# LayerNorm variance and scale broadcast rebuilt on quadrant matmuls, with the depthwise-convolution taps redistributed between engines

A Trainium2 kernel in raw Bass, reviewed for correctness before it was run.

## The reference

~~~python
import numpy as np
import jax
import jax.numpy as jnp
def _softmax(x, axis=-1):
    return jax.nn.softmax(x, axis=axis)
def _gelu(x):
    return jax.nn.gelu(x, approximate=True)
def _silu(x):
    return jax.nn.silu(x)
def _sigmoid(x):
    return jax.nn.sigmoid(x)
def _layernorm(x, axis=-1, eps=1e-05):
    m = jnp.mean(x, axis=axis, keepdims=True)
    v = jnp.var(x, axis=axis, keepdims=True)
    return (x - m) / jnp.sqrt(v + eps)
def _scatter_add(tgt, idx, src, axis=0):
    return tgt.at[idx].add(src)
def _segment_sum(src, seg, n):
    return jax.ops.segment_sum(src, seg, n)
kernel_name = 'mk_conv_preact_d2_conv_nchw256_r2_3f93f1'
def setup_inputs(seed: int=0):
    np.random.seed(seed)
    _w = jnp.asarray
    def _rec_inputs():
        import jax
        import jax.numpy as jnp
        _gk = jax.random.key(seed)
        x = -0.0005207 + 1.001 * jax.random.normal(jax.random.fold_in(_gk, 1), (2, 128, 32, 32), jnp.float32)
        return x
    x = _rec_inputs()
    def _L0_conv_setup():
        import jax, jax.numpy as jnp
        import numpy as np
        CHANNELS = 128
        HEADS = 8
        HEAD_DIM = CHANNELS // HEADS
        SCALE = HEAD_DIM ** (-0.5)
        key = jax.random.key(seed)
        ks = jax.random.split(key, 9)
        x = jax.random.normal(ks[0], (2, CHANNELS, 32, 32), dtype=jnp.float32)
        def w(k):
            bound = 1.0 / np.sqrt(HEAD_DIM)
            return jax.random.uniform(k, (HEADS, HEAD_DIM, HEAD_DIM), dtype=jnp.float32, minval=-bound, maxval=bound)
        def b(k):
            bound = 1.0 / np.sqrt(HEAD_DIM)
            return jax.random.uniform(k, (HEADS, HEAD_DIM), dtype=jnp.float32, minval=-bound, maxval=bound)
        return {'x': x, 'Wq': w(ks[1]), 'bq': b(ks[2]), 'Wk': w(ks[3]), 'bk': b(ks[4]), 'Wv': w(ks[5]), 'bv': b(ks[6]), 'Wp': w(ks[7]), 'bp': b(ks[8])}
    _L0_conv_all = _L0_conv_setup()
    _L0_conv_in = {k: v for k, v in _L0_conv_all.items() if k in ('Wq', 'bq', 'Wk', 'bk', 'Wv', 'bv', 'Wp', 'bp')}
    del _L0_conv_all
    def _L1_conv_setup():
        import jax, jax.numpy as jnp
        import numpy as np
        from jax import lax
        B, DIM, H, W = (32, 128, 56, 56)
        HID = 4 * DIM
        EPS = 1e-06
        key = jax.random.key(seed)
        ks = jax.random.split(key, 8)
        x = jax.random.normal(ks[0], (B, DIM, H, W), dtype=jnp.float32)
        conv_w = jax.random.normal(ks[1], (DIM, 1, 7, 7), dtype=jnp.float32) * 0.05
        conv_b = jax.random.normal(ks[2], (DIM,), dtype=jnp.float32) * 0.01
        ln_g = jnp.ones((DIM,), dtype=jnp.float32)
        ln_b = jnp.zeros((DIM,), dtype=jnp.float32)
        w1 = jax.random.normal(ks[3], (DIM, HID), dtype=jnp.float32) * (1.0 / np.sqrt(DIM))
        b1 = jax.random.normal(ks[4], (HID,), dtype=jnp.float32) * 0.01
        w2 = jax.random.normal(ks[5], (HID, DIM), dtype=jnp.float32) * (1.0 / np.sqrt(HID))
        b2 = jax.random.normal(ks[6], (DIM,), dtype=jnp.float32) * 0.01
        return {'x': x, 'conv_w': conv_w, 'conv_b': conv_b, 'ln_g': ln_g, 'ln_b': ln_b, 'w1': w1, 'b1': b1, 'w2': w2, 'b2': b2}
    _L1_conv_all = _L1_conv_setup()
    _L1_conv_in = {k: v for k, v in _L1_conv_all.items() if k in ('conv_w', 'conv_b', 'ln_g', 'ln_b', 'w1', 'b1', 'w2', 'b2')}
    del _L1_conv_all
    return {'x': x, 'L0_conv_Wq': _L0_conv_in['Wq'], 'L0_conv_bq': _L0_conv_in['bq'], 'L0_conv_Wk': _L0_conv_in['Wk'], 'L0_conv_bk': _L0_conv_in['bk'], 'L0_conv_Wv': _L0_conv_in['Wv'], 'L0_conv_bv': _L0_conv_in['bv'], 'L0_conv_Wp': _L0_conv_in['Wp'], 'L0_conv_bp': _L0_conv_in['bp'], 'L1_conv_conv_w': _L1_conv_in['conv_w'], 'L1_conv_conv_b': _L1_conv_in['conv_b'], 'L1_conv_ln_g': _L1_conv_in['ln_g'], 'L1_conv_ln_b': _L1_conv_in['ln_b'], 'L1_conv_w1': _L1_conv_in['w1'], 'L1_conv_b1': _L1_conv_in['b1'], 'L1_conv_w2': _L1_conv_in['w2'], 'L1_conv_b2': _L1_conv_in['b2']}
def reference(x, L0_conv_Wq, L0_conv_bq, L0_conv_Wk, L0_conv_bk, L0_conv_Wv, L0_conv_bv, L0_conv_Wp, L0_conv_bp, L1_conv_conv_w, L1_conv_conv_b, L1_conv_ln_g, L1_conv_ln_b, L1_conv_w1, L1_conv_b1, L1_conv_w2, L1_conv_b2):
    import jax
    import jax.numpy as jnp
    def _L0_conv_ref(x, Wq, bq, Wk, bk, Wv, bv, Wp, bp):
        import jax, jax.numpy as jnp
        import numpy as np
        CHANNELS = 128
        HEADS = 8
        HEAD_DIM = CHANNELS // HEADS
        SCALE = HEAD_DIM ** (-0.5)
        b_, c, h, w = x.shape
        n = h * w
        xh = x.reshape(b_, HEADS, HEAD_DIM, n)
        proj = lambda W, bias, t: jnp.einsum('god,bgdn->bgon', W, t) + bias[None, :, :, None]
        q = proj(Wq, bq, xh)
        k = proj(Wk, bk, xh)
        v = proj(Wv, bv, xh)
        attn = jnp.einsum('bgdi,bgdj->bgij', q, k) * SCALE
        attn = jax.nn.softmax(attn, axis=-1)
        out = jnp.einsum('bgij,bgdj->bgdi', attn, v)
        out = proj(Wp, bp, out)
        return out.reshape(b_, c, h, w)
    def _L1_conv_ref(x, conv_w, conv_b, ln_g, ln_b, w1, b1, w2, b2):
        import jax, jax.numpy as jnp
        import numpy as np
        from jax import lax
        B, DIM, H, W = (32, 128, 56, 56)
        HID = 4 * DIM
        EPS = 1e-06
        dim = x.shape[1]
        y = lax.conv_general_dilated(x, conv_w, window_strides=(1, 1), padding=((3, 3), (3, 3)), dimension_numbers=('NCHW', 'OIHW', 'NCHW'), feature_group_count=dim)
        y = y + conv_b[None, :, None, None]
        y = jnp.transpose(y, (0, 2, 3, 1))
        mu = jnp.mean(y, axis=-1, keepdims=True)
        var = jnp.mean(jnp.square(y - mu), axis=-1, keepdims=True)
        y = (y - mu) * lax.rsqrt(var + EPS) * ln_g + ln_b
        h = jax.nn.gelu(jnp.einsum('bhwc,cf->bhwf', y, w1) + b1, approximate=False)
        y = jnp.einsum('bhwf,fc->bhwc', h, w2) + b2
        return jnp.transpose(y, (0, 3, 1, 2))
    def _gn(v, G=32, eps=1e-05):
        B_, C_, H_, W_ = v.shape
        g = v.reshape(B_, G, C_ // G, H_, W_)
        m = jnp.mean(g, axis=(2, 3, 4), keepdims=True)
        s = jnp.var(g, axis=(2, 3, 4), keepdims=True)
        return ((g - m) / jnp.sqrt(s + eps)).reshape(v.shape)
    def _ln_c(v, eps=1e-06):
        m = jnp.mean(v, axis=1, keepdims=True)
        s = jnp.var(v, axis=1, keepdims=True)
        return (v - m) / jnp.sqrt(s + eps)
    def _ln_t(v, eps=1e-05):
        m = jnp.mean(v, axis=-1, keepdims=True)
        s = jnp.var(v, axis=-1, keepdims=True)
        return (v - m) / jnp.sqrt(s + eps)
    def _to_tokens(v):
        B_, C_, H_, W_ = v.shape
        return v.reshape(B_, C_, H_ * W_).transpose(0, 2, 1)
    def _from_tokens(t, like):
        B_, C_, H_, W_ = like.shape
        return t.transpose(0, 2, 1).reshape(B_, C_, H_, W_)
    x = x + _L0_conv_ref(_gn(x), L0_conv_Wq, L0_conv_bq, L0_conv_Wk, L0_conv_bk, L0_conv_Wv, L0_conv_bv, L0_conv_Wp, L0_conv_bp)
    x = x + _L1_conv_ref(_gn(x), L1_conv_conv_w, L1_conv_conv_b, L1_conv_ln_g, L1_conv_ln_b, L1_conv_w1, L1_conv_b1, L1_conv_w2, L1_conv_b2)
    return x
_drawn_inputs = setup_inputs
def setup_inputs(seed=0):
    import zlib
    import numpy as np
    out = dict(_drawn_inputs(seed))
    spreads = {'L1_conv_ln_g': (1.0, 0.2), 'L1_conv_ln_b': (0.0, 0.1)}
    factors = {'L0_conv_bq': 8.0,
     'L0_conv_bk': 8.0,
     'L1_conv_conv_b': 3.369,
     'L1_conv_b1': 8.0,
     'L1_conv_b2': 6.578}
    for name, (base, spread) in spreads.items():
        noise = np.random.default_rng([zlib.crc32(name.encode()), seed]).standard_normal(out[name].shape)
        drawn = base * np.exp(spread * noise) if base else spread * noise
        out[name] = jnp.asarray(drawn.astype(out[name].dtype))
    for name, factor in factors.items():
        out[name] = (out[name] * factor).astype(out[name].dtype)
    return out
~~~

## The kernel before

This version passed the check below.

Parts that the change does not touch are left out, as marked.

~~~python
from contextlib import ExitStack
import concourse.bass as bass
from concourse import mybir
F32 = mybir.dt.float32
BF16 = mybir.dt.bfloat16
ACT = mybir.ActivationFunctionType
ALU = mybir.AluOpType
AX = mybir.AxisListType
P = 128
B = 2
HEADS, D = 8, 16
SIDE = 32
N = SIDE * SIDE
T = B * HEADS
NT = N // P
HALF = N // 2
PARTS = 3
STACK = 6 * D
ROWS = STACK + PARTS
Q_ORDER = (0, 1, 2, 0, 1, 0)
K_ORDER = (0, 0, 0, 1, 1, 2)
SCALE = float(D) ** -0.5
VW = 32
PR = 4
KS = 7
PAD = KS // 2
WIDE = SIDE + 2 * PAD
PADDED = WIDE * WIDE
SHIFTS = 4
CG = P // SHIFTS
GROUPS = P // CG
SPAN = 2
TAPS = GROUPS * KS * SPAN
HID = 4 * P
FC = HID // P
PE_ROWS = (4, 4)
DVE_TAPS = (12, 12)
POOL_TAPS = tuple(KS * KS - KS * PE_ROWS[b] - DVE_TAPS[b] for b in range(B))
PIECES = ((0, 0, N), (1, 0, HALF), (1, HALF, N))
TOP = SIDE // 2 + PAD
GN_EPS = 1e-5
LN_EPS = 1e-6
(C_WQ, C_WK, C_WV, C_WP, C_ID, C_CENTRE, C_GROUP, C_MEAN, C_ONES, C_MASK) = range(0, 10 * P, P)
C_TAPS = C_MASK + CG
C_CONV = C_TAPS + TAPS
C_COLS = C_CONV + KS * KS
(V_BQ, V_BK, V_BP, V_CB, V_G, V_B, V_B2, V_B1) = range(C_COLS, C_COLS + 8)
C_END = V_B1 + FC
FINISH = HEADS + 1
OT_AT = 128
LAG = 3
def maxima_plan():
    tiles = [(s, i) for s in range(T) for i in range(NT)]
    first = [tiles.pop(0) for _ in range(2 * NT - LAG)]
    counts = [[1] * NT for _ in range(T)]
    counts[FINISH] = [1] * LAG + [0, 0, 1, 2, 1]
    for t in range(FINISH + 1, FINISH + 5):
        counts[t][NT - 1] = 2
    return first, [[[tiles.pop(0) for _ in range(n) if tiles] for n in head] for head in counts]
def turned(t):
    return LAG + 3 if t == FINISH + 1 else LAG + 2
def build(nc, x, wpack, bvrow, ones3, w1, w2, out):
    parts_dram = nc.dram_tensor("parts_dram", (2, B, PARTS, HEADS, D, N), BF16, kind="Internal").ap()
    pad_dram = nc.dram_tensor("pad_dram", (B, P, PADDED + SHIFTS), F32, kind="Internal").ap()
    first_tiles, plan = maxima_plan()
    with ExitStack() as ctx:
        def sb(name, shape, dt=F32):
            return ctx.enter_context(nc.sbuf_tensor(name, shape, dt))
        def sem(name):
            return ctx.enter_context(nc.semaphore(name))
# ... lines 71 to 77 left out
        ks = sb("ks", [P, T * N], BF16)
        va = sb("va", [P, T * NT * VW])
        pr = sb("pr", [P, PR, N])
        mx = sb("mx", [P, 2, NT])
        mres = sb("mres", [P, 2, NT])
        mlast = sb("mlast", [P, 2, NT])
        mparts = sb("mparts", [P, 2, PARTS * NT], BF16)
        mrows = sb("mrows", [PARTS * NT, 2, P], BF16)
        idb = sb("idb", [P, P], BF16)
        u = sb("u", [P, 2, 2 * P])
        rden = sb("rden", [P, 2, 4, 2])
        ot = sb("ot", [P, NT, T * D])
        oc = sb("oc", [P, B, N])
        x1 = xs
        xpad = sb("xpad", [P, PADDED + SHIFTS])
        xr = sb("xr", [P, GROUPS, PADDED + SHIFTS])
        wt = sb("wt", [P, TAPS, CG])
        gn_tiles = [[sb(f"gn{k}_{n}", [P, m]) for n, m in (("stats", 12), ("chan", 2), ("dev", 1), ("spread", 1), ("vareps", 1), ("rstd", 1), ("mean", 1))]
                    for k in range(2 * B)]
        vareps = sb("vareps", [P, len(PIECES), NT])
        rstd = sb("rstd", [P, len(PIECES), NT])
        zeros = sb("zeros", [P, NT])
        power = sb("power", [P, NT])
        loaded = sb("loaded", [P, 1])
        warm = sb("warm", [P, HALF], BF16)
        b1s = sb("b1s", [P, FC])
        w1s = sb("w1s", [P, HID])
        w1g = sb("w1g", [P, HID])
        w2s = sb("w2s", [P, FC, P])
        ps = ctx.enter_context(nc.psum_tensor("ps", [P, 8, HALF], F32))
        sm = [ps[:, 2 * i:2 * i + 2, :].rearrange("p a n -> p (a n)") for i in range(2)]
        st = [ps[:, 4 + i, :] for i in range(2)]
        pv = ps[:, 6, :]
        mi = ps[:, 7, :]
        mt = mi[0:PARTS * NT, 0:P // 2].bitcast(BF16)
        otp = mi[:, OT_AT:OT_AT + 2 * P].rearrange("p (k q v) -> p q k v", q=4, v=VW)
        spare = qs[:, 0:HEADS * N].bitcast(F32)
        acc = [spare[:, b * N:(b + 1) * N] for b in range(B)]
        acc_pool = spare[:, 2 * N:3 * N]
        product = spare[:, 3 * N:4 * N]
        y = [rest[:, b, :] for b in range(B)]
        whole = part[:, :, :, :].rearrange("p i n c -> p (i n c)").bitcast(F32)
        yc = [whole[:, b * N:(b + 1) * N] for b in range(B)]
        sq = y
        yn = xn
        diag = whole[:, B * N:(B + 1) * N]
        hid = [ks[:, 0:HEADS * N].bitcast(F32).rearrange("p (f n) -> p f n", f=FC), pr]
        fin = [oc[:, b, :] for b in range(B)]
        lower = ps[:, 4:6, :].rearrange("p a n -> p (a n)")
        conv_out = sm[0]
        centred = sm[1]
        mlp_out = lower
        def var_out(k):
            return sm[0][:, 0:NT] if k == 0 else pv[:, NT * k:NT * k + tiles(k)]
        def scale_out(k):
            return sm[1] if k == 0 else mi
        def tiles(k):
            return (PIECES[k][2] - PIECES[k][1]) // P
        ident = w[:, C_ID:C_ID + P]
        centre = w[:, C_CENTRE:C_CENTRE + P]
        group = w[:, C_GROUP:C_GROUP + P]
        ones = w[:, C_ONES:C_ONES + P]
        spreadm = ones
        def vec(c, n=1):
            return w[:, c:c + n]
        def image(tile):
            return tile.rearrange("p (a c) -> p a c", c=SIDE)
        def window(k, tap):
            _, lo, hi = PIECES[k]
            dy, dx = tap // KS, tap % KS
            return xpad[:, 0:PADDED].rearrange("p (a c) -> p a c", c=WIDE)[
                :, lo // SIDE + dy:hi // SIDE + dy, dx:dx + SIDE]
        def weight(tap):
            return w[:, C_CONV + tap:C_CONV + tap + 1]
        made = {}
        def S(name, b=None):
            full = name if b is None else f"{name}_{b}"
            if full not in made:
                made[full] = sem(full)
            return made[full]
        s_ready = sem("s_ready")
        max_done = sem("max_done")
# ... lines 160 to 171 left out
        def later(t, n):
            return not isinstance(t, int) or t >= n
        def gn_stats(v, n, source, arrived):
            stats, chan, _, _, _, _, _ = gn_tiles[n]
            for c in range(2):
                v.wait_ge(*arrived(c))
                nc.vector.bn_stats(stats[:, 6 * c:6 * c + 6],
                                   source[:, c * HALF:(c + 1) * HALF]).then_inc(S("gn_stats"), 1)
            v.wait_ge(S("gn_stats"), 2 * n + 2)
            nc.vector.bn_aggr(chan[:, :], stats[:, :]).then_inc(S("gn_chan"), 1)
        def gn_spread(v, n):
            _, chan, dev, spread, _, _, mean = gn_tiles[n]
            v.wait_ge(S("gn_mean"), n + 1)
            v.wait_ge(S("gn_chan"), n + 1)
            nc.vector.tensor_copy(mean[:, :], mi[:, 2 * n:2 * n + 1]).then_inc(S("gn_mean2"), 1)
            v.wait_ge(S("gn_mean2"), n + 1)
            nc.vector.tensor_tensor(dev[:, :], chan[:, 0:1], mean[:, :], ALU.subtract).then_inc(S("gn_dev"), 1)
            v.wait_ge(S("gn_dev"), n + 1)
            nc.vector.scalar_tensor_tensor(out=spread[:, :], in0=dev[:, :], scalar=dev[:, 0:1], in1=chan[:, 1:2],
                                           op0=ALU.mult, op1=ALU.add).then_inc(S("gn_spread"), 1)
        def gn_vareps(v, n):
            v.wait_ge(S("gn_var"), n + 1)
            nc.vector.tensor_scalar(gn_tiles[n][4][:, :], mi[:, 2 * n + 1:2 * n + 2], GN_EPS, None, ALU.add)\
                .then_inc(S("gn_ve"), 1)
        def gn_apply(v, n, source, dest, done):
            rs, mean = gn_tiles[n][5:7]
            v.wait_ge(S("gn_rstd"), n + 1)
            if len(dest.shape) == 2:
                nc.vector.tensor_scalar(dest, source, mean[:, 0:1], rs[:, 0:1],
                                        ALU.subtract, ALU.mult).then_inc(done, 1)
            else:
                for c in range(2):
                    rows = slice(c * SIDE // 2, (c + 1) * SIDE // 2)
                    nc.vector.tensor_scalar(dest[:, rows, :], image(source)[:, rows, :], mean[:, 0:1], rs[:, 0:1],
                                            ALU.subtract, ALU.mult).then_inc(done, 1)
        def gn_pe_mean(t, n):
            t.wait_ge(S("gn_chan"), n + 1)
# ... lines 209 to 214 left out
        def gn_pool(g, n):
            ve, rs = gn_tiles[n][4:6]
            g.wait_ge(S("gn_ve"), n + 1)
            nc.gpsimd.tensor_tensor(rs[:, :], ve[:, :], power[:, 0:1], ALU.pow).then_inc(S("gn_rstd"), 1)
        @block.sync
        def _(sp):
# ... lines 221 to 285 left out
            for k, (b, lo, hi) in enumerate(PIECES):
                sp.wait_ge(S("fin", k), 1)
                sp.dma_start(out[b][:, lo:hi], fin[b][:, lo:hi]).then_inc(S("out"), 16)
            sp.wait_ge(S("out"), 16 * len(PIECES))
        @block.gpsimd
        def _(g):
            nc.gpsimd.memset(power[:, :], -0.5).then_inc(S("power"), 1)
            nc.gpsimd.memset(zeros[:, :], 0.0).then_inc(S("power"), 1)
            nc.gpsimd.memset(warm[:, :], 0.0).then_inc(S("warm"), 1)
            nc.gpsimd.memset(va[:, :], 0.0).then_inc(S("va0"), 1)
            g.wait_ge(S("va0"), 1)
            nc.gpsimd.memset(va[:, :].rearrange("p (t v) -> p t v", v=VW)[:, :, D:D + 1], 1.0).then_inc(S("va0"), 1)
            g.wait_ge(S("power"), 2)
            g.wait_ge(S("w"), 16)
            nc.gpsimd.tensor_copy(idb[:, :], ident).then_inc(S("idb"), 1)
            gn_pool(g, 0)
            gn_pool(g, 1)
            nc.gpsimd.memset(xpad[:, :], 0.0).then_inc(S("xpad0"), 1)
            nc.gpsimd.tensor_tensor(
                wt[:, :, :], w[:, C_TAPS:C_CONV].rearrange("p (m a) -> p m a", a=1).broadcast_to([P, TAPS, CG]),
                w[:, C_MASK:C_MASK + CG].rearrange("p (a c) -> p a c", a=1).broadcast_to([P, TAPS, CG]),
                ALU.mult).then_inc(S("wt"), 1)
            def split_max(s, r):
                if later(s, 2):
                    g.wait_ge(mt_ready, s - 1)
                g.wait_ge(max_done, NT * s + NT)
                hi, mid, lo = (mparts[:, r, n * NT:(n + 1) * NT] for n in range(PARTS))
                nc.gpsimd.tensor_tensor(hi, zeros[:, :], mx[:, r, :], ALU.subtract).then_inc(m_step, 1)
                g.wait_ge(m_step, 5 * s + 1)
                nc.gpsimd.tensor_tensor(mres[:, r, :], mx[:, r, :], hi, ALU.add).then_inc(m_step, 1)
                g.wait_ge(m_step, 5 * s + 2)
                nc.gpsimd.tensor_tensor(mid, zeros[:, :], mres[:, r, :], ALU.subtract).then_inc(m_step, 1)
                g.wait_ge(m_step, 5 * s + 3)
                nc.gpsimd.tensor_tensor(mlast[:, r, :], mres[:, r, :], mid, ALU.add).then_inc(m_step, 1)
                g.wait_ge(m_step, 5 * s + 4)
                nc.gpsimd.tensor_tensor(lo, zeros[:, :], mlast[:, r, :], ALU.subtract).then_inc(m_step, 1)
            split_max(0, 0)
            split_max(1, 1)
            def conv_taps(lo, hi):
                for k in range(lo, min(hi, POOL_TAPS[0])):
                    tap = KS * PE_ROWS[0] + DVE_TAPS[0] + k
                    if k == 0:
                        g.wait_ge(S("xpad", 0), 2)
                        nc.gpsimd.tensor_scalar(image(acc_pool), window(0, tap), weight(tap), 0.0, ALU.mult, ALU.add)\
                            .then_inc(S("pool_tap", 0), 1)
                    else:
                        g.wait_ge(S("pool_tap", 0), k)
                        nc.gpsimd.tensor_scalar(image(product), window(0, tap), weight(tap), 0.0, ALU.mult, ALU.add)\
                            .then_inc(S("pool_product"), 1)
                        g.wait_ge(S("pool_product"), k)
                        nc.gpsimd.tensor_tensor(acc_pool, acc_pool, product, ALU.add).then_inc(S("pool_tap", 0), 1)
            def add_products(h, lo, hi):
                for k in range(max(lo, 1), min(hi, POOL_TAPS[1])):
                    m = (POOL_TAPS[1] - 1) * h + k - 1
                    g.wait_ge(S("act_product"), POOL_TAPS[1] * h + k + 1)
                    if m:
                        g.wait_ge(S("pool_tap", 1), m)
                    half = acc_pool[:, h * HALF:(h + 1) * HALF]
                    nc.gpsimd.tensor_tensor(half, half, product[:, m % 2 * HALF:(m % 2 + 1) * HALF], ALU.add)\
                        .then_inc(S("pool_tap", 1), 1)
            def ln_pow(k):
                g.wait_ge(S("ln_ve", k), 1)
                nc.gpsimd.tensor_tensor(rstd[:, k, 0:tiles(k)], vareps[:, k, 0:tiles(k)], power[:, 0:tiles(k)],
                                        ALU.pow).then_inc(S("ln_rstd", k), 1)
            with g.Fori(1, (FINISH + 1) // 2 + 1) as pair:
                split_max(2 * pair, 0)
                split_max(2 * pair + 1, 1)
            gn_pool(g, B)
            split_max(FINISH + 3, 0)
            conv_taps(0, 2)
            for s in range(FINISH + 4, T):
                split_max(s, s % 2)
                conv_taps(3 * (s - FINISH - 4) + 2, 3 * (s - FINISH - 4) + 5)
            conv_taps(3 * (T - FINISH - 4) + 2, POOL_TAPS[0])
            ln_pow(0)
            gn_pool(g, B + 1)
            add_products(0, 0, POOL_TAPS[1])
            add_products(1, 0, 4)
            ln_pow(1)
            add_products(1, 4, POOL_TAPS[1])
            ln_pow(2)
        @block.scalar
        def _(a):
            a.wait_ge(S("power"), 2)
            nc.scalar.activation(loaded[:, :], zeros[:, 0:1], ACT.Exp).then_inc(S("loaded"), 1)
            a.wait_ge(S("w"), 16)
            a.wait_ge(S("va0"), 2)
            for b in range(B):
                for i in range(2):
                    a.wait_ge(S(f"proj{i}", b), 1)
                    if b:
                        a.wait_ge(S(f"sent{i}0", b - 1), 16)
                    nc.scalar.activation(part[:, i, 0, :], sm[i], ACT.Identity, bias=vec(V_BQ + i)).then_inc(S(f"part{i}0", b), 1)
                    if b:
                        a.wait_ge(S(f"part{i}2", b - 1), 1)
# ... lines 381 to 395 left out
            def copy_u(t, r):
                a.wait_ge(pv_done, NT * t + NT)
                if later(t, 2):
                    a.wait_ge(ot_ready, t - 1)
                nc.scalar.activation(u[:, r, :], pv[:, 0:2 * P], ACT.Copy).then_inc(u_ready, 1)
            def head(t, r, turn=LAG + 2, also={}):
                for j in range(NT):
                    for c in range(2):
# ... lines 404 to 406 left out
                        nc.scalar.activation(pr[:, j % PR, c * HALF:(c + 1) * HALF], st[c], ACT.Exp,
                                             scale=SCALE).then_inc(exp_done, 1)
                    if j == 0 and later(t, 1):
                        copy_u(t - 1, 1 - r)
# ... lines 411 to 414 left out
            def copy_oc():
                a.wait_ge(S("ot_T", 0), 1)
                nc.scalar.activation(oc[:, 0, :], sm[0], ACT.Copy).then_inc(S("oc", 0), 1)
            copy_max(0, 0)
            head(0, 0)
# ... lines 420 to 425 left out
            def ln_square(k):
                b, lo, hi = PIECES[k]
                a.wait_ge(S("centred", k), 1)
                nc.scalar.activation(sq[b][:, lo:hi], centred[:, lo:hi], ACT.Square).then_inc(S("sq", k), 1)
                nc.scalar.activation(yc[b][:, lo:hi], centred[:, lo:hi], ACT.Copy).then_inc(S("yc", k), 1)
            def gelus(k, first=0, end=FC):
# ... lines 432 to 454 left out
            a.wait_ge(S("ot_T", 1), 1)
            nc.scalar.activation(oc[:, 1, 0:HALF], lower[:, 0:HALF], ACT.Copy).then_inc(S("oc", 1), 1)
            gelus(0)
            products(0, 0, POOL_TAPS[1])
# ... lines 459 to 466 left out
        def _(v):
# ... lines 468 to 478 left out
            def split_mid(b, i):
                v.wait_ge(S(f"rest{i}", b), 1)
                if b:
                    v.wait_ge(S(f"sent{i}1", b - 1), 16)
                nc.vector.tensor_copy(part[:, i, 1, :], rest[:, i, :]).then_inc(S(f"part{i}1", b), 1)
            def split_low(b, i):
                v.wait_ge(S(f"part{i}1", b), 1)
# ... lines 486 to 507 left out
            def maxima(s, r, i):
                v.wait_ge(s_ready, NT * s + (i + 1))
                if i == 0 and later(s, 2):
                    v.wait_ge(m_step, 5 * s - 5)
                nc.vector.tensor_reduce(mx[:, r, i:i + 1], sm[i % 2], AX.X, ALU.max).then_inc(max_done, 1)
            def normalise(t, r):
                v.wait_ge(ot_ready, t + 1)
                nc.vector.reciprocal(rden[:, r, :, :], otp[:, :, :, D]).then_inc(rd_ready, 1)
                v.wait_ge(rd_ready, t + 1)
                nc.vector.tensor_tensor(
                    ot[:, :, bass.ds(t * D, D)].rearrange("p (q k) d -> p q k d", k=2),
                    otp[:, :, :, 0:D],
                    rden[:, r, :, :].rearrange("p q (k a) -> p q k a", a=1).broadcast_to([P, 4, 2, D]), ALU.mult).then_inc(ot_done, 1)
            def head(t, r, also={}):
                for i in range(NT):
# ... lines 523 to 533 left out
            def residual():
                v.wait_ge(S("projp", 0), 1)
                nc.vector.scalar_tensor_tensor(out=x1[:, 0, :], in0=sm[1], scalar=vec(V_BP), in1=xs[:, 0, :],
                                               op0=ALU.add, op1=ALU.add).then_inc(S("x1", 0), 1)
            inner = xpad[:, 0:PADDED].rearrange("p (a c) -> p a c", c=WIDE)[:, PAD:PAD + SIDE, PAD:PAD + SIDE]
            def conv_taps(k, lo, hi=None):
                b, first, end = PIECES[k]
                before = DVE_TAPS[b] * (k - b)
                sums = image(acc[b][:, first:end])
                for n in range(lo, DVE_TAPS[b] if hi is None else min(hi, DVE_TAPS[b])):
                    tap = KS * PE_ROWS[b] + n
                    if n == 0:
                        v.wait_ge(S("xpad", b), 2)
                        if b == 0:
                            v.wait_ge(st_ready, 2 * NT * (HEADS + 1))
                        nc.vector.tensor_scalar(sums, window(k, tap), weight(tap), vec(V_CB), ALU.mult, ALU.add)\
                            .then_inc(S("dve_tap", b), 1)
                    else:
                        v.wait_ge(S("dve_tap", b), before + n)
                        nc.vector.scalar_tensor_tensor(out=sums, in0=window(k, tap), scalar=weight(tap), in1=sums,
                                                       op0=ALU.mult, op1=ALU.add).then_inc(S("dve_tap", b), 1)
            def conv_sum(k):
                b, lo, hi = PIECES[k]
                v.wait_ge(S("dve_tap", b), DVE_TAPS[b] * (k - b + 1))
                v.wait_ge(S("pool_tap", b), (POOL_TAPS[b] - b) * (k - b + 1))
                nc.vector.tensor_tensor(acc[b][:, lo:hi], acc[b][:, lo:hi], acc_pool[:, lo:hi], ALU.add)\
                    .then_inc(S("acc", k), 1)
                v.wait_ge(S("acc", k), 1)
                v.wait_ge(S(f"conv{lo // HALF}", b), 1)
                v.wait_ge(S(f"conv{hi // HALF - 1}", b), 1)
                nc.vector.tensor_tensor(y[b][:, lo:hi], conv_out[:, lo:hi], acc[b][:, lo:hi], ALU.add)\
                    .then_inc(S("y", k), 1)
            def ln_root(k):
                v.wait_ge(S("ln_var", k), 1)
                nc.vector.tensor_scalar(vareps[:, k, 0:tiles(k)], var_out(k), LN_EPS, None, ALU.add)\
                    .then_inc(S("ln_ve", k), 1)
            def ln_diag(k):
                v.wait_ge(S("ln_rstd", k), 1)
                if k:
                    v.wait_ge(S("scale", k - 1), 1)
                nc.vector.tensor_tensor(
                    diag[:, 0:tiles(k) * P].rearrange("p (i c) -> p i c", c=P),
                    ident.rearrange("p (a c) -> p a c", a=1).broadcast_to([P, tiles(k), P]),
                    rstd[:, k, 0:tiles(k)].rearrange("p (i a) -> p i a", a=1).broadcast_to([P, tiles(k), P]), ALU.mult)\
                    .then_inc(S("diag", k), 1)
            def ln_apply(k):
                b, lo, hi = PIECES[k]
                v.wait_ge(S("scale", k), 1)
                v.wait_ge(S("yc", k), 1)
                nc.vector.tensor_tensor(yn[:, b, lo:hi], yc[b][:, lo:hi], scale_out(k)[:, 0:hi - lo], ALU.mult)\
                    .then_inc(S("yn", k), 1)
            def output(k):
                b, lo, hi = PIECES[k]
                v.wait_ge(S("mlp", k), 1)
                nc.vector.scalar_tensor_tensor(out=fin[b][:, lo:hi], in0=mlp_out[:, lo:hi], scalar=vec(V_B2),
                                               in1=x1[:, b, lo:hi], op0=ALU.add, op1=ALU.add).then_inc(S("fin", k), 1)
            for s, i in first_tiles:
                maxima(s, s, i)
            head(0, 0, {4: lambda: split_low(1, 0)})
            head(1, 1, {4: lambda: split_low(1, 1)})
            with v.Fori(1, FINISH // 2) as pair:
                head(2 * pair, 0)
                head(2 * pair + 1, 1)
            def apply_mid():
                v.wait_ge(S("xpad0"), 1)
                gn_apply(v, B, x1[:, 0, :], inner, S("xpad", 0))
            also = {FINISH: {LAG + 1: residual},
                    FINISH + 1: {4: lambda: gn_stats(v, B, x1[:, 0, :], lambda c: (S("x1", 0), 1))},
                    FINISH + 2: {0: lambda: gn_spread(v, B), 2: lambda: gn_vareps(v, B), 4: apply_mid}}
            for t in range(FINISH - 1, T - 2):
                head(t, t % 2, also.get(t, {}))
            v.wait_ge(S("w12"), 32)
            nc.vector.tensor_scalar(w1g[:, :], w1s[:, :], vec(V_G), None, ALU.mult).then_inc(S("w1g"), 1)
            conv_taps(0, 0, 3)
            v.wait_ge(S("lnb"), 1)
            nc.vector.tensor_tensor(b1s[:, :], sm[1][:, 0:FC], vec(V_B1, FC), ALU.add).then_inc(S("b1"), 1)
            conv_taps(0, 3, 8)
            normalise(T - 3, 1)
            conv_taps(0, 8)
            conv_sum(0)
            ln_root(0)
            ln_diag(0)
            normalise(T - 2, 0)
            ln_apply(0)
            normalise(T - 1, 1)
            v.wait_ge(S("ot_T", 1), 2)
            nc.vector.tensor_copy(oc[:, 1, HALF:N], lower[:, HALF:N]).then_inc(S("oc_low"), 1)
            for c in range(2):
                v.wait_ge(S("projp", 1), c + 1)
                cols = slice(c * HALF, (c + 1) * HALF)
                nc.vector.scalar_tensor_tensor(out=x1[:, 1, cols], in0=lower[:, cols], scalar=vec(V_BP),
                                               in1=xs[:, 1, cols], op0=ALU.add, op1=ALU.add).then_inc(S("x1", 1), 1)
            gn_stats(v, B + 1, x1[:, 1, :], lambda c: (S("x1", 1), c + 1))
            gn_spread(v, B + 1)
            gn_vareps(v, B + 1)
            for h in range(2):
                v.wait_ge(S(f"pad_sent{h}", 0), 16)
            v.wait_ge(S("pool_tap", 0), POOL_TAPS[0])
            gn_apply(v, B + 1, x1[:, 1, :], inner, S("xpad", 1))
            conv_taps(1, 0)
            output(0)
            conv_sum(1)
            conv_taps(2, 0, 5)
            ln_root(1)
            conv_taps(2, 5, 6)
            ln_diag(1)
            conv_taps(2, 6, 8)
            ln_apply(1)
            conv_taps(2, 8)
            conv_sum(2)
            ln_root(2)
            ln_diag(2)
            ln_apply(2)
            output(1)
            output(2)
        @block.tensor
        def _(t_):
            def project(b, i):
                t_.wait_ge(S("xn", b), 1)
                if b:
                    t_.wait_ge(S(f"part{i}0", b - 1), 1)
                    t_.wait_ge(S(f"rest{i}", b - 1), 1)
                for c in range(2):
                    last = nc.tensor.matmul(sm[i][:, c * HALF:(c + 1) * HALF], vec(C_WQ + i * P, P),
                                            xn[:, b, c * HALF:(c + 1) * HALF], start=True, stop=True)
                last.then_inc(S(f"proj{i}", b), 1)
            def project_v(b):
                t_.wait_ge(S("bv"), 16)
                if b:
                    t_.wait_ge(S("va", b - 1), 1)
                for j in range(NT):
                    o = st[j // 4][:, (j % 4) * P:(j % 4 + 1) * P]
                    nc.tensor.matmul(o, xn[:, b, j * P:(j + 1) * P], vec(C_WV, P), start=True, stop=False)
                    last = nc.tensor.matmul(o, ones[0:1, :], bv[:, :], start=False, stop=True)
                last.then_inc(S("projv", b), 1)
            def keep_busy(n):
                for _ in range(n):
                    nc.tensor.matmul(pv, warm[:, 0:P], warm[:, :], start=True, stop=True)
            t_.wait_ge(S("warm"), 1)
            keep_busy(14)
# ... lines 674 to 697 left out
            def turn_max(s, r):
# ... lines 699 to 701 left out
                if later(s, 2):
                    t_.wait_ge(ot_done, s - 1)
                nc.tensor.transpose(mt, mparts[:, r, :], idb[:, :]).then_inc(mt_ready, 1)
            def turn_u(t, r):
                t_.wait_ge(u_ready, t + 1)
# ... lines 707 to 715 left out
            def scores_t(t, j):
                for c in range(2):
                    if not (isinstance(t, int) and 2 * NT * t + 2 * j + c < 2):
                        t_.wait_ge(exp_done, 2 * NT * t + (2 * j + c - 1))
                    nc.tensor.matmul(st[c], ks[0:ROWS, bass.ds(t * N + j * P, P)],
                                     qs[0:ROWS, bass.ds(t * N + c * HALF, HALF)],
                                     start=True, stop=True).then_inc(st_ready, 1)
            def times_v(t, r, j):
                if j == 0:
# ... lines 725 to 780 left out
            for t in range(T - 2):
# ... lines 782 to 785 left out
                head(t, t % 2, turned(t), also.get(t, ()))
            def conv(b, half, lo, hi):
                if lo == 0:
                    t_.wait_ge(S(f"rep{half}", b), 16 * SHIFTS)
                for m in range(lo, hi):
                    dy, e = m // SPAN, m % SPAN
                    at = (dy + half * SIDE // 2) * WIDE + e * SHIFTS
                    for g in range(GROUPS):
                        rows = xr[:, g, at:at + SIDE // 2 * WIDE].rearrange("p (a c) -> p a c", c=WIDE)
                        last = nc.tensor.matmul(conv_out[g * CG:(g + 1) * CG, half * HALF:(half + 1) * HALF],
                                                wt[:, g * KS * SPAN + m, :], rows[:, :, 0:SIDE],
                                                start=(m == 0), stop=(m == PE_ROWS[b] * SPAN - 1))
                if hi == PE_ROWS[b] * SPAN:
                    last.then_inc(S(f"conv{half}", b), 1)
            def first_bias():
                t_.wait_ge(S("w12"), 32)
                t_.wait_ge(S("wt"), 1)
                t_.wait_ge(max_done, NT * T)
                for f in range(FC):
                    last = nc.tensor.matmul(sm[1][:, f:f + 1], w1s[:, f * P:(f + 1) * P], vec(V_B), start=True, stop=True)
                last.then_inc(S("lnb"), 1)
            def banks(k):
                _, lo, hi = PIECES[k]
                return [slice(c, c + HALF) for c in range(lo, hi, HALF)]
            def centre_out(k):
                b = PIECES[k][0]
                t_.wait_ge(S("y", k), 1)
                t_.wait_ge(S("b1"), 1)
                for cols in banks(k):
                    last = nc.tensor.matmul(centred[:, cols], centre, y[b][:, cols], start=True, stop=True)
                last.then_inc(S("centred", k), 1)
            def ln_var(k):
                b, lo, _ = PIECES[k]
                t_.wait_ge(S("sq", k), 1)
                if k == 2:
                    t_.wait_ge(S("ln_ve", 1), 1)
                for i in range(tiles(k)):
                    last = nc.tensor.matmul(var_out(k)[:, i:i + 1], sq[b][:, lo + i * P:lo + (i + 1) * P],
                                            vec(C_MEAN), start=True, stop=True)
                last.then_inc(S("ln_var", k), 1)
            def ln_scale(k):
                t_.wait_ge(S("diag", k), 1)
                t_.wait_ge(S("yn", 1) if k == 2 else S("yc", k), 1)
                for c in range(len(banks(k))):
                    last = nc.tensor.matmul(scale_out(k)[:, c * HALF:(c + 1) * HALF], ones,
                                            diag[:, c * HALF:(c + 1) * HALF], start=True, stop=True)
                last.then_inc(S("scale", k), 1)
            def mlp(k, f, c=None):
                b = PIECES[k][0]
                if f == 0:
                    t_.wait_ge(S("yn", k), 1)
                    t_.wait_ge(S("w1g"), 1)
                elif f >= 2:
                    t_.wait_ge(S("gelu"), FC * k + f - 1)
                for n, cols in enumerate(banks(k)):
                    if c is None or c == n:
                        last = nc.tensor.matmul(sm[f % 2][:, cols], w1g[:, f * P:(f + 1) * P],
                                                yn[:, b, cols], start=True, stop=True)
                if c != 0:
                    last.then_inc(S("hid"), 1)
            def mlp_down(k, f):
                b = PIECES[k][0]
                t_.wait_ge(S("gelu"), FC * k + f + 1)
                if f == 0:
                    if k:
                        t_.wait_ge(S("fin", 0), 1)
                    else:
                        t_.wait_ge(S("x1", 1), 2)
                for cols in banks(k):
                    last = nc.tensor.matmul(mlp_out[:, cols], w2s[:, f, :], hid[b][:, f, cols],
                                            start=(f == 0), stop=(f == FC - 1), skip_group_check=True)
                if f == FC - 1:
                    last.then_inc(S("mlp", k), 1)
            units = PE_ROWS[0] * SPAN
            head(T - 2, 0, also=[(0, first_bias)] + [(n * 7 // units + 1, conv, 0, 0, n, n + 1) for n in range(units)])
            head(T - 1, 1, None, also=[(n * 2 // units, conv, 0, 1, n, n + 1) for n in range(units)]
                 + [(3, centre_out, 0), (5, ln_var, 0), (7, ln_scale, 0)])
            times_v(T - 1, 1, NT - 1)
# ... lines 864 to 867 left out
            for i in range(NT):
                last = nc.tensor.transpose(lower[:, i * P:(i + 1) * P], ot[:, i, P:2 * P], ident)
                if i % (NT // 2) == NT // 2 - 1:
                    last.then_inc(S("ot_T", 1), 1)
            mlp(0, 1, 0)
            for c, done in enumerate((S("oc", 1), S("oc_low"))):
                t_.wait_ge(done, 1)
                nc.tensor.matmul(lower[:, c * HALF:(c + 1) * HALF], vec(C_WP, P), oc[:, 1, c * HALF:(c + 1) * HALF],
                                 start=True, stop=True).then_inc(S("projp", 1), 1)
            mlp(0, 1, 1)
            mlp(0, 2)
            gn_pe_mean(t_, B + 1)
            gn_pe_var(t_, B + 1)
            mlp(0, 3)
            for f in range(FC):
                mlp_down(0, f)
            units = PE_ROWS[1] * SPAN
            conv(1, 0, 0, units)
            conv(1, 1, 0, units // 2)
            centre_out(1)
            conv(1, 1, units // 2, units - 1)
            ln_var(1)
            conv(1, 1, units - 1, units)
            ln_scale(1)
            mlp(1, 0)
            mlp(1, 1)
            centre_out(2)
            mlp(1, 2)
            ln_var(2)
            mlp(1, 3)
            mlp_down(1, 0)
            ln_scale(2)
            for f in range(1, FC):
                mlp_down(1, f)
            mlp(2, 0)
            mlp(2, 1)
            for f in range(2, FC):
                mlp(2, f)
                mlp_down(2, f - 2)
            for f in range(2, FC):
                mlp_down(2, f)
    return nc
def kernel(**inputs):
    import numpy as np
    import concourse.bacc as bacc
    from concourse.bass_utils import run_bass_kernel_spmd
    def get(name):
        return np.ascontiguousarray(inputs[name])
    def heads_on_diagonal(m):
        full = np.zeros((P, P), m.dtype)
        for h in range(HEADS):
            full[h * D:(h + 1) * D, h * D:(h + 1) * D] = m[h].T
        return full
    f32 = np.float32
    eye = np.eye(P, dtype=f32)
    centre = (eye - np.full((P, P), 1.0 / P, f32)).astype(f32)
    in_group = np.kron(np.eye(P // 4, dtype=f32), np.full((4, 4), 0.25, f32))
    mask = np.tile(np.eye(CG, dtype=f32), (SHIFTS, 1))
# ... lines 926 to 947 left out
    args = [nc.dram_tensor(n, a.shape, mybir.dt.from_np(a.dtype), kind="ExternalInput").ap()
            for n, a in arrays.items()]
    out = nc.dram_tensor("out", (B, P, N), F32, kind="ExternalOutput").ap()
# ... lines 951 to 954 left out
~~~

## The change

The LayerNorm variance is now computed with the mean matrix as a 32-column stationary operand, so each quarter of a piece's tokens fills one 32-partition quadrant of PSUM. The rstd rows are then spread over all partitions by a broadcast identity column, which removes the `diag` buffer and its Vector step. Batch 0 of the convolution moves one kernel row from TensorE to Vector and GpSimd. The Vector and TensorE streams are reordered so that tap work fills the waits of the LayerNorm chain.

~~~diff
--- before.py
+++ after.py
@@ -32,10 +32,10 @@
 SPAN = 2
 TAPS = GROUPS * KS * SPAN
 HID = 4 * P
 FC = HID // P
-PE_ROWS = (4, 4)
-DVE_TAPS = (12, 12)
+PE_ROWS = (3, 4)
+DVE_TAPS = (15, 12)
 POOL_TAPS = tuple(KS * KS - KS * PE_ROWS[b] - DVE_TAPS[b] for b in range(B))
 PIECES = ((0, 0, N), (1, 0, HALF), (1, HALF, N))
 TOP = SIDE // 2 + PAD
 GN_EPS = 1e-5
@@ -93,12 +93,12 @@
         xr = sb("xr", [P, GROUPS, PADDED + SHIFTS])
         wt = sb("wt", [P, TAPS, CG])
         gn_tiles = [[sb(f"gn{k}_{n}", [P, m]) for n, m in (("stats", 12), ("chan", 2), ("dev", 1), ("spread", 1), ("vareps", 1), ("rstd", 1), ("mean", 1))]
                     for k in range(2 * B)]
-        vareps = sb("vareps", [P, len(PIECES), NT])
-        rstd = sb("rstd", [P, len(PIECES), NT])
+        vareps = sb("vareps", [P, len(PIECES), N // 4])
+        rstd = sb("rstd", [P, len(PIECES), N // 4])
         zeros = sb("zeros", [P, NT])
-        power = sb("power", [P, NT])
+        power = sb("power", [P, N // 4])
         loaded = sb("loaded", [P, 1])
         warm = sb("warm", [P, HALF], BF16)
         b1s = sb("b1s", [P, FC])
         w1s = sb("w1s", [P, HID])
@@ -119,26 +119,24 @@
         whole = part[:, :, :, :].rearrange("p i n c -> p (i n c)").bitcast(F32)
         yc = [whole[:, b * N:(b + 1) * N] for b in range(B)]
         sq = y
         yn = xn
-        diag = whole[:, B * N:(B + 1) * N]
         hid = [ks[:, 0:HEADS * N].bitcast(F32).rearrange("p (f n) -> p f n", f=FC), pr]
         fin = [oc[:, b, :] for b in range(B)]
         lower = ps[:, 4:6, :].rearrange("p a n -> p (a n)")
         conv_out = sm[0]
         centred = sm[1]
         mlp_out = lower
         def var_out(k):
-            return sm[0][:, 0:NT] if k == 0 else pv[:, NT * k:NT * k + tiles(k)]
+            return sm[0][:, 0:quarter(k)] if k == 0 else pv[:, P * k:P * k + quarter(k)]
         def scale_out(k):
             return sm[1] if k == 0 else mi
-        def tiles(k):
-            return (PIECES[k][2] - PIECES[k][1]) // P
+        def quarter(k):
+            return (PIECES[k][2] - PIECES[k][1]) // 4
         ident = w[:, C_ID:C_ID + P]
         centre = w[:, C_CENTRE:C_CENTRE + P]
         group = w[:, C_GROUP:C_GROUP + P]
         ones = w[:, C_ONES:C_ONES + P]
-        spreadm = ones
         def vec(c, n=1):
             return w[:, c:c + n]
         def image(tile):
             return tile.rearrange("p (a c) -> p a c", c=SIDE)
@@ -344,9 +342,9 @@
                     nc.gpsimd.tensor_tensor(half, half, product[:, m % 2 * HALF:(m % 2 + 1) * HALF], ALU.add)\
                         .then_inc(S("pool_tap", 1), 1)
             def ln_pow(k):
                 g.wait_ge(S("ln_ve", k), 1)
-                nc.gpsimd.tensor_tensor(rstd[:, k, 0:tiles(k)], vareps[:, k, 0:tiles(k)], power[:, 0:tiles(k)],
+                nc.gpsimd.tensor_tensor(rstd[:, k, 0:quarter(k)], vareps[:, k, 0:quarter(k)], power[:, 0:quarter(k)],
                                         ALU.pow).then_inc(S("ln_rstd", k), 1)
             with g.Fori(1, (FINISH + 1) // 2 + 1) as pair:
                 split_max(2 * pair, 0)
                 split_max(2 * pair + 1, 1)
@@ -564,19 +562,10 @@
                 nc.vector.tensor_tensor(y[b][:, lo:hi], conv_out[:, lo:hi], acc[b][:, lo:hi], ALU.add)\
                     .then_inc(S("y", k), 1)
             def ln_root(k):
                 v.wait_ge(S("ln_var", k), 1)
-                nc.vector.tensor_scalar(vareps[:, k, 0:tiles(k)], var_out(k), LN_EPS, None, ALU.add)\
+                nc.vector.tensor_scalar(vareps[:, k, 0:quarter(k)], var_out(k), LN_EPS, None, ALU.add)\
                     .then_inc(S("ln_ve", k), 1)
-            def ln_diag(k):
-                v.wait_ge(S("ln_rstd", k), 1)
-                if k:
-                    v.wait_ge(S("scale", k - 1), 1)
-                nc.vector.tensor_tensor(
-                    diag[:, 0:tiles(k) * P].rearrange("p (i c) -> p i c", c=P),
-                    ident.rearrange("p (a c) -> p a c", a=1).broadcast_to([P, tiles(k), P]),
-                    rstd[:, k, 0:tiles(k)].rearrange("p (i a) -> p i a", a=1).broadcast_to([P, tiles(k), P]), ALU.mult)\
-                    .then_inc(S("diag", k), 1)
             def ln_apply(k):
                 b, lo, hi = PIECES[k]
                 v.wait_ge(S("scale", k), 1)
                 v.wait_ge(S("yc", k), 1)
@@ -606,14 +595,13 @@
             nc.vector.tensor_scalar(w1g[:, :], w1s[:, :], vec(V_G), None, ALU.mult).then_inc(S("w1g"), 1)
             conv_taps(0, 0, 3)
             v.wait_ge(S("lnb"), 1)
             nc.vector.tensor_tensor(b1s[:, :], sm[1][:, 0:FC], vec(V_B1, FC), ALU.add).then_inc(S("b1"), 1)
-            conv_taps(0, 3, 8)
+            conv_taps(0, 3, 5)
             normalise(T - 3, 1)
-            conv_taps(0, 8)
+            conv_taps(0, 5)
             conv_sum(0)
             ln_root(0)
-            ln_diag(0)
             normalise(T - 2, 0)
             ln_apply(0)
             normalise(T - 1, 1)
             v.wait_ge(S("ot_T", 1), 2)
@@ -631,19 +619,17 @@
             v.wait_ge(S("pool_tap", 0), POOL_TAPS[0])
             gn_apply(v, B + 1, x1[:, 1, :], inner, S("xpad", 1))
             conv_taps(1, 0)
             output(0)
+            conv_taps(2, 0, 3)
             conv_sum(1)
-            conv_taps(2, 0, 5)
+            conv_taps(2, 3, 8)
             ln_root(1)
-            conv_taps(2, 5, 6)
-            ln_diag(1)
-            conv_taps(2, 6, 8)
+            conv_taps(2, 8, 11)
             ln_apply(1)
-            conv_taps(2, 8)
+            conv_taps(2, 11)
             conv_sum(2)
             ln_root(2)
-            ln_diag(2)
             ln_apply(2)
             output(1)
             output(2)
         @block.tensor
@@ -818,18 +804,21 @@
                 b, lo, _ = PIECES[k]
                 t_.wait_ge(S("sq", k), 1)
                 if k == 2:
                     t_.wait_ge(S("ln_ve", 1), 1)
-                for i in range(tiles(k)):
-                    last = nc.tensor.matmul(var_out(k)[:, i:i + 1], sq[b][:, lo + i * P:lo + (i + 1) * P],
-                                            vec(C_MEAN), start=True, stop=True)
+                for q in range(4):
+                    last = nc.tensor.matmul(var_out(k)[q * VW:(q + 1) * VW, :], w[:, C_MEAN:C_MEAN + VW],
+                                            sq[b][:, lo + q * quarter(k):lo + (q + 1) * quarter(k)],
+                                            start=True, stop=True)
                 last.then_inc(S("ln_var", k), 1)
             def ln_scale(k):
-                t_.wait_ge(S("diag", k), 1)
+                t_.wait_ge(S("ln_rstd", k), 1)
                 t_.wait_ge(S("yn", 1) if k == 2 else S("yc", k), 1)
-                for c in range(len(banks(k))):
-                    last = nc.tensor.matmul(scale_out(k)[:, c * HALF:(c + 1) * HALF], ones,
-                                            diag[:, c * HALF:(c + 1) * HALF], start=True, stop=True)
+                for q in range(4):
+                    last = nc.tensor.matmul(scale_out(k)[:, q * quarter(k):(q + 1) * quarter(k)],
+                                            ident[:, q * VW:q * VW + 1].broadcast_to([P, P]),
+                                            rstd[:, k, 0:quarter(k)],
+                                            start=True, stop=True)
                 last.then_inc(S("scale", k), 1)
             def mlp(k, f, c=None):
                 b = PIECES[k][0]
                 if f == 0:
@@ -882,13 +871,13 @@
             for f in range(FC):
                 mlp_down(0, f)
             units = PE_ROWS[1] * SPAN
             conv(1, 0, 0, units)
-            conv(1, 1, 0, units // 2)
+            conv(1, 1, 0, 2)
             centre_out(1)
-            conv(1, 1, units // 2, units - 1)
+            conv(1, 1, 2, units - 2)
             ln_var(1)
-            conv(1, 1, units - 1, units)
+            conv(1, 1, units - 2, units)
             ln_scale(1)
             mlp(1, 0)
             mlp(1, 1)
             centre_out(2)
~~~

## The check

The check is the build for the chip, then a run in the instruction-level simulator with its race detector on. The run must end, and the outputs must be finite and agree with the reference within bounds. The ways it can end:

A. it passes
B. a data race: two accesses to the same memory (SBUF, PSUM or DRAM) that nothing orders, a PSUM bank conflict among them
C. a semaphore race: a wait that different increments can meet, or an increment or clear that is not ordered with a wait and can change what the wait sees
D. deadlock or hang: instructions wait on each other for ever, whether the build finds the cycle, the simulator stops, or the run times out
E. NaN or inf turns up in an output or on the way
F. wrong values: finite, but they differ from the reference by more than the check allows
G. a read of memory that was never written or still holds another tile's data, or an access out of bounds
H. the build refuses the kernel: no space, an operand or instruction that the hardware rules do not allow, or a check of the builder such as low-precision accumulation
I. the chip stops the program with an error

## The review, before the run

**Tap coverage.** For batch 0, `PE_ROWS[0]=3` covers taps 0–20, Vector covers 21–35 and `POOL_TAPS[0]=49-21-15=13` covers 36–48.
- Vector runs 0–3, 3–5 and 5–15. `conv_sum(0)` waits for `dve_tap` 15 and `pool_tap` 13.
- GpSimd runs 0–2, 2–5, 5–8, 8–11, and then `conv_taps(11, POOL_TAPS[0])` does 11 and 12, a call that used to be empty.
- On TensorE `units` is 6. The positions are 1..6 for half 0 and 0,0,0,1,1,1 for half 1. `stop` and the `conv` increment fall at m=5.
- Batch 1 keeps 28+12+9.

**Variance shape.** `quarter` is 256 for piece 0 and 128 for the others.
- Each `ln_var` matmul is [128,32]ᵀ × [128,quarter] into partitions 32q..32q+31. This is the placement `conv` already uses with `CG`=32.
- Four quadrants fill all 128 partitions, so `ln_root` and `ln_pow` read no unwritten data.
- This needs 32 equal columns in `C_MEAN`. The host fill is not shown, but the block is 128 wide.

**Scale.** The column `ident[:, q*VW:q*VW+1]` selects row 32q, so output column `q*quarter+n` is the rstd of token `lo+q*quarter+n`, as `ln_apply` expects.
- The matmuls are 256 or 128 columns wide and none crosses a bank.
- Each is start and stop, so clearing written-bits harms no open sum. `conv(1,1)` stays open in bank 1 while `ln_var(1)` writes bank 6.
- The zero-step stationary operand is new here; no stated rule forbids it.

**PSUM reuse.**
- `ln_var(0)` writes bank 0 after `sq(0)`, which follows `y(0)`, the last read of `conv_out`.
- `ln_scale(0)` overwrites `centred` after `yc(0)`.
- `mlp(0,0)` writes bank 0 only after the chain ln_ve → ln_rstd → scale → yn, so `ln_root(0)` has finished its read.
- `ln_var(2)` shares bank 6 with the `ln_root(1)` read and keeps `wait_ge(S("ln_ve", 1), 1)`.
- `ln_scale(2)` reuses `mi` after `yn(1)`.
- Dropping `diag` removes its reuse hazard. `rstd` and `vareps` have a separate slice per k.

**Semaphore counts.** `conv_taps(2,0,3)` now precedes `conv_sum(1)`, so `dve_tap_1` can stand at 15 when 12 is awaited. All increments come from Vector in order, and the twelfth belongs to piece 1's last tap. The `x1` increments followed by the `gn_stats` wait for 1 already work this way. Piece 2 writes the other half of `acc[1]`.

**Deadlock.**
- GpSimd keeps its `split_max` order. The extra taps follow `split_max(15)` and need only `xpad`.
- `turn_max(15)` needs `normalise(T-3)`, which now comes after five taps instead of eight.
- `normalise(T-2)` follows `ln_root(0)` without waiting for rstd, which is looser than before.
- For piece 1 the chain is y → centred → sq → ln_var → ln_root → ln_pow → ln_scale → ln_apply. Each stage sits before its consumer in every visible stream.

**xpad and product reuse.** Batch 1's `gn_apply` waits on `pool_tap_0 >= POOL_TAPS[0]`, which follows the new count.

**Numerics.** Only summation order changes. Variance plus epsilon is positive, so `pow` is safe.

**Least trusted place: SBUF space.** `vareps` and `rstd` grow from 96 to 3072 bytes per partition each, and `power` from 32 to 1024. The seven hidden allocation lines match `w`, `bv`, `xs`, `xn`, `part`, `rest` and `qs`.
- With 32-byte padding the sum is about 212,032 bytes.
- The Trainium skill's SBUF page gives 224 KiB less a 16 KiB descriptor scratch, or about 208 KiB.
- That leaves about 800 bytes, which is enough unless alignment is coarser or hidden tensors exist.

The removed names `tiles`, `diag` and `spreadm` have no remaining visible use.

Chances: A 80%, B 3%, C 2%, D 2%, E 1%, F 2%, G 1%, H 8%, I 1%.

Forecast: A

## The result

The version passed the check.

## An earlier try

An earlier version of this change failed with a data race:

~~~text
PsumBankConflict: PSUM bank conflict (core 0): PE WRITE(ps) and the earlier PE WRITE(ps) both use PSUM bank 2, partitions 0-31, and nothing orders them: the earlier instruction is PE instruction #1203 and engine PE is only synchronized with PE instructions through #1192. PSUM collision: two Tensor Engine matmuls from different row tiles (stationary operands at SBUF partitions 0 and 32, tiling mode 32x128) write the same PSUM bank quadrant (partitions 0-127 and 0-127) without ordering. The PE array runs different row tiles of one tiling mode concurrently; on trn2 this is NRT error 1004 (PSUM_COLLISION) at 4 or more fp32 columns per matmul and silently wrong sums at 1-2 columns. Order the two with a semaphore wait, or put them on different banks. (neuron-cc's scheduler fences such pairs, in a pass concourse does not run; Tile serializes the accesses to each PSUM bank.)
Prior Instruction I-3745 :  PE Matmult wait:S[yc_0]>=1 out=[dt.float32@ps_set+1024:[[4096, 128], [1, 256]]] in=[dt.float32@rstd_set:[[768, 1], [1, 256]], dt.float32@w_set+1024:[[1300, 1], [1, 128]]] start_tensor_calc=True stop_tensor_calc=True tile_size=(32, 128) tile_position=(0, 0) 
[cut]
~~~

From that version to this one:

~~~diff
--- before.py
+++ after.py
@@ -130,19 +130,18 @@
             return sm[0][:, 0:quarter(k)] if k == 0 else pv[:, P * k:P * k + quarter(k)]
         def scale_out(k):
             return sm[1] if k == 0 else mi
         def quarter(k):
             return (PIECES[k][2] - PIECES[k][1]) // 4
         ident = w[:, C_ID:C_ID + P]
         centre = w[:, C_CENTRE:C_CENTRE + P]
         group = w[:, C_GROUP:C_GROUP + P]
         ones = w[:, C_ONES:C_ONES + P]
-        spreadm = ones
         def vec(c, n=1):
             return w[:, c:c + n]
         def image(tile):
             return tile.rearrange("p (a c) -> p a c", c=SIDE)
         def window(k, tap):
             _, lo, hi = PIECES[k]
             dy, dx = tap // KS, tap % KS
             return xpad[:, 0:PADDED].rearrange("p (a c) -> p a c", c=WIDE)[
                 :, lo // SIDE + dy:hi // SIDE + dy, dx:dx + SIDE]
@@ -810,19 +809,20 @@
                     last = nc.tensor.matmul(var_out(k)[q * VW:(q + 1) * VW, :], w[:, C_MEAN:C_MEAN + VW],
                                             sq[b][:, lo + q * quarter(k):lo + (q + 1) * quarter(k)],
                                             start=True, stop=True)
                 last.then_inc(S("ln_var", k), 1)
             def ln_scale(k):
                 t_.wait_ge(S("ln_rstd", k), 1)
                 t_.wait_ge(S("yn", 1) if k == 2 else S("yc", k), 1)
                 for q in range(4):
                     last = nc.tensor.matmul(scale_out(k)[:, q * quarter(k):(q + 1) * quarter(k)],
-                                            ones[q * VW:q * VW + 1, :], rstd[q * VW:q * VW + 1, k, 0:quarter(k)],
+                                            ident[:, q * VW:q * VW + 1].broadcast_to([P, P]),
+                                            rstd[:, k, 0:quarter(k)],
                                             start=True, stop=True)
                 last.then_inc(S("scale", k), 1)
             def mlp(k, f, c=None):
                 b = PIECES[k][0]
                 if f == 0:
                     t_.wait_ge(S("yn", k), 1)
                     t_.wait_ge(S("w1g"), 1)
                 elif f >= 2:
                     t_.wait_ge(S("gelu"), FC * k + f - 1)
~~~

## Which parts matter

Each of these was run through the same check:

- the change without its part at lines 36 to 37 (from `PE_ROWS = (4, 4)`) of the kernel before: passed the check

## Why

**Scale matmuls, the riskiest place.** For piece 0 `scale_out(0)` is `sm[1]`, banks 2 and 3, and `quarter(0)` is 256. So q=0 and q=1 both write bank 2 on all 128 partitions, and q=2 and q=3 both write bank 3. For pieces 1 and 2 all four 128-column writes land in `mi`, bank 7.

The earlier try used `ones[q * VW:q * VW + 1, :]` with `rstd[q * VW:q * VW + 1, k, 0:quarter(k)]`. These are one-row operands starting at partitions 0, 32, 64 and 96. The tool reported row tiles at partitions 0 and 32 writing bank 2 with nothing to order them. Program order on TensorE does not keep different row tiles of one tiling mode from running at the same time, and the only semaphore increment is on the last of the four matmuls.

The passing version uses `ident[:, q * VW:q * VW + 1].broadcast_to([P, P])` against `rstd[:, k, 0:quarter(k)]`. Both operands start at partition 0 and span all 128 rows, so the four matmuls no longer sit in different row tiles. Apart from one dead name, this edit is the whole difference between the failing version and the passing one, so it decides the matter.

**The new form reads every row of `rstd`.** The column selects row 32q with a one, and every other row is multiplied by zero, so each must be finite. `ln_var` makes it so: `w[:, C_MEAN:C_MEAN + VW]` has 32 columns, and four quarters fill four quadrants. `ln_root`, `ln_pow` and the full `memset(power[:, :], -0.5)` then cover all 128 partitions. A one-column stationary operand there would leave 31 partitions per quadrant holding older PSUM data. A negative value there would become NaN under `pow`, and zero times NaN stays NaN (not run).

**Variance matmuls share a bank too.** They differ in output quadrant, not in row group: each contracts over all 128 partitions and writes 32 of its own. The Trainium skill's page "PSUM — Partial Sum Buffer" allows different column tiles in one bank on disjoint partitions. `conv` already wrote this way.

**Hand-offs.** `ln_scale` waits on `ln_rstd`, which follows `ln_ve`, which follows `ln_var`. `rstd` and `vareps` have a slice per k, so no piece overwrites another's. `ln_var(2)` shares bank 6 with the read in `ln_root(1)` and waits on `S("ln_ve", 1)`. `ln_scale(2)` reuses bank 7 after `S("yn", 1)`. In the TensorE stream both come after `mlp(1, 0)`, which already waits for `S("yn", 1)`, and `yn` of piece 1 follows its `ln_ve`. So these two waits repeat an order that the stream has anyway.

**Moved taps.** Batch 0 is 21 + 15 + 13 = 49. `conv_sum(0)` takes its counts from `DVE_TAPS` and `POOL_TAPS`, and the wait before `gn_apply(v, B + 1, ...)` takes its count from `POOL_TAPS`, so both follow the new split. The change without lines 36 to 37 also passed, so the LayerNorm rebuild does not depend on the new split.

In `conv_taps(2, 0, 3)` the semaphore may pass 12 before `conv_sum(1)` waits for 12. The increments come from Vector in order, and piece 2 writes the other half of `acc[1]`.

**Not settled.** The Scalar stream's product loop and the host packing are partly left out, so their part rests on the passing run. No run isolates the reordered Vector and TensorE streams. The exact SBUF margin is not shown, only that the build accepted it.

## On a chip

The simulator pass shows ordering and values but no chip run, so the zero-step stationary operand and the four column tiles writing one bank in `ln_var` have not been run on silicon here. The second rests on the Trainium skill's PSUM page, which allows different column tiles in one bank on disjoint partitions; for the first, nothing shown gives a measurement.

## The review in hindsight

The forecast was right. The hand-off chain and PSUM reuse were traced correctly, with the explicit waits named: `ln_ve` for bank 6 and `yn` for `mi`. It did not note that the earlier wait for `S("yn", 1)` in `mlp(1, 0)` already covers both.

There is a real gap at `ln_scale`. The review says "The matmuls are 256 or 128 columns wide and none crosses a bank", then turns to written-bits and the zero step. It never asks whether several matmuls writing one bank without a semaphore may run at the same time. They are safe because both operands span all 128 partitions from partition 0. The earlier try failed at exactly this spot with one-row operands. The least-trusted place was given to SBUF space instead, which the build accepted.

A smaller flaw is "This needs 32 equal columns in `C_MEAN`". Only row 32q is selected, so only the first column must be the mean. The other 31 need only give a finite rstd. The review also did not say that the full contraction makes the finiteness of every `rstd` row matter.

## What to carry to other kernels

When several matmuls write one PSUM bank and quadrant without a semaphore between them, check the partition at which each stationary operand starts. Short operands at 0, 32, 64 and 96 become different row tiles, and program order does not serialise different row tiles of one tiling mode. Contracting over all 128 rows with a one-hot column removes the row tiles, but every row of the moving operand must then be written and finite. Different column tiles that write disjoint partitions of one bank are a separate case, and a permitted one where their row tiles do not differ.
